# A change to a kernel

A Trainium2 kernel in raw Bass. Each change is traced through the code before it is run; then its result is given, and at the end why.

## The inputs

The reference program's inputs, by name, type and shape:

~~~text
x: float32 [6250, 64]
src: int32 [206250]
dst: int32 [206250]
edge_attr_4: float32 [206250, 4]
L0_gnn_WM: float32 [4, 128, 64]
L0_gnn_bM: float32 [4, 64]
L0_gnn_WU: float32 [4, 1216, 64]
L0_gnn_bU: float32 [4, 64]
L0_gnn_gamma_t: float32 [4, 64]
L0_gnn_beta_t: float32 [4, 64]
L0_gnn_Wmix: float32 [4, 64, 64]
L0_gnn_bmix: float32 [4, 64]
L0_gnn_gamma_o: float32 [4, 64]
L0_gnn_beta_o: float32 [4, 64]
~~~

## The kernel

This version passes the check below. Parts that the changes do not touch are left out, as marked.

~~~python
import math
from contextlib import ExitStack
import concourse.bass as bass
from concourse import mybir
F32, I32, I16, BF16 = mybir.dt.float32, mybir.dt.int32, mybir.dt.int16, mybir.dt.bfloat16
ALU = mybir.AluOpType
ACT = mybir.ActivationFunctionType
AX = mybir.AxisListType
ds = bass.ds
P = 128
N = 6250
E = 206250
D = 64
LAYERS = 4
AGGS = 6
DELTA = 2.5
EPS = 1e-5
HUGE = 3.0e38
NP = 125
TILES = 50
HALF = 25
FC = HALF * NP
BATCH = 4
BATCHES = -(-HALF // BATCH)
WIDE = BATCH * NP
STEPS = [slice(m * WIDE, min((m + 1) * WIDE, FC)) for m in range(BATCHES)]
BLOCK = 550
BLOCKS = E // BLOCK
SEARCHES = TILES + 1
PICKED = [0, 6, 17, 34, SEARCHES]
FOUND_FIRST = 40
ROUND = 64
WIN_STEP, WIN = 16, ROUND + 16
WINDOWS = E // WIN_STEP + 1
WIN_DIRECT = (E - WIN) // WIN_STEP + 1
TAIL0 = WIN_DIRECT * WIN_STEP
TAIL_REAL = E - TAIL0
TAIL = (WINDOWS - WIN_DIRECT - 1) * WIN_STEP + WIN
LIST = TILES * ROUND
CH = 482
NCH = 13
QP = CH * NCH
BLOCK_W = 9 * D // 2
RING = 5
STREAM, GROUPS = 5, TILES // RING
BLOCK_BITS = -(1 << 23) + 0xFF80
GB = RING * CH
EBLK = 3
VROWS = TILES // 2
SEL = 64 + VROWS - 1
RT = TILES
TT = RT + 1
DUMMY = RT
ACCW = 4 * D
# ... lines 55 to 73 left out
PLAN = planned()
ROUNDS = PLAN[0]
WIDTH = [sum(c > r for c in PLAN) for r in range(ROUNDS)]
FIRST = [sum(WIDTH[:r]) for r in range(ROUNDS + 1)]
STATIC = FIRST[ROUNDS]
GC, RING_G = 3, 5
BY_ROUND = [(r, t, min(GC, WIDTH[r] - t)) for r in range(ROUNDS) for t in range(0, WIDTH[r], GC)]
SPREAD = [(k + 0.5) / len(part) for part in ([g for g in BY_ROUND if g[2] > 1], [g for g in BY_ROUND if g[2] == 1])
          for k in range(len(part))]
COL_GROUPS = [g for _, g in sorted(zip(SPREAD, sorted(BY_ROUND, key=lambda g: g[2] == 1)))]
LEAD = [g for g in COL_GROUPS if g[1] >= HALF][:14]
COL_GROUPS = LEAD + [g for g in COL_GROUPS if g not in LEAD]
SLOT_COLS = [sum(w for _, _, w in COL_GROUPS[b::RING_G]) for b in range(RING_G)]
COL_SPAN = (56, 580)
AHEAD = 12
REST = RT * ROUND
BINS = ROUND + 4
COUNTING = P
BIG_TILES = -(-(E // (ROUND + 1)) // P)
BIG_GROUP = 4
BT = BINS * TILES
SCAN_CHUNKS = 8
SCAN = BT // SCAN_CHUNKS
PAY = D + 4
W_BB, W_U0, W_MIX, W_BM, W_U, W_COL = 0, 128, 256, 384, 448, 1024
W_ALL = W_COL + 6
C_BMIX, C_GT, C_BT, C_GO, C_BO, C_BU = (W_COL + i for i in range(6))
PAIRS = [(1, 2), (0, 5), (3, 4)]
M_GROUPS = [(0, 4, 8), (4, 10, 24), (10, 16, 32), (16, 23, 40), (23, HALF, TILES)]
REST_LOADS = 6 + 6 + 12 + 1
def batch_of(m):
    return m * BATCH, min(BATCH, HALF - m * BATCH)
def blocks_of(m):
    j0, n = batch_of(m)
    return [a * HALF + j for a in range(2) for j in range(j0, j0 + n)]
ORDER = [s for m in range(BATCHES) for s in blocks_of(m)]
BATCH_AT = [m for m in range(BATCHES) for _ in blocks_of(m)]
def build(nc, x, src, dst, WM, bM, WU, bU, gamma_t, beta_t, Wmix, bmix, gamma_o, beta_o, out):
    assert E == BLOCKS * BLOCK and BLOCKS <= 512 and N == NP * TILES
    assert BT == SCAN * SCAN_CHUNKS and SCAN <= 512 and QP >= N
    windows = nc.dram_tensor("windows", (WINDOWS, WIN), I32).ap()
    pos_d = nc.dram_tensor("pos_d", (RT * P, PAY), I32).ap()
    table = nc.dram_tensor("table", (N, 2 * D), F32).ap()
    left = nc.dram_tensor("left", (RT * P, ACCW), F32).ap()
    ohd = nc.dram_tensor("ohd", (NCH * GROUPS, NP + 1, GB), BF16).ap()
    vd = nc.dram_tensor("vd", (TILES, QP), BF16).ap()
    dense_d = nc.dram_tensor("dense_d", (2, P, QP), F32).ap()
# ... lines 121 to 124 left out
    with ExitStack() as ctx:
        def sb(name, shape, dt=F32):
            return ctx.enter_context(nc.sbuf_tensor(name, shape, dt))
        def sem(name):
            return ctx.enter_context(nc.semaphore(name))
        accL = sb("accL", [P, TT * ACCW])
        split = sb("split", [P, TILES, 3, 3 * D], BF16)
        RE = sb("RE", [P, (STREAM + 2) * GB // 2])
        scr = sb("scr", [P, 3136])
        hT = sb("hT", [P, FC])
        rows = sb("rows", [P, 16, 2 * D])
        lists = sb("lists", [P, RT * PAY], I32)
        CNT = sb("CNT", [P, RT])
        W = sb("W", [P, W_ALL])
        WAB = sb("WAB", [P, LAYERS, P])
        ident = sb("ident", [P, P])
        fold = sb("fold", [P, P])
        HD = sb("HD", [P, TILES, 2])
        AA = sb("AA", [P, TILES, 2])
        RDEN = sb("RDEN", [P, TILES])
# ... lines 145 to 159 left out
        aggb = sb("aggb", [P, 1536])
        bank = [ctx.enter_context(nc.psum_tensor(f"bank{i}", [P, 512], F32)) for i in range(8)]
        G, SB = [bank[2 + i] for i in range(RING)], bank[7]
        TPS, APS, UPS, BPS = [bank[0], bank[1]], [bank[2], bank[3]], [bank[4], bank[5]], [bank[6], bank[7]]
        HPS = [UPS[k][:, 6 * D:6 * D + NP] for k in range(2)]
        (c_nmu, c_std, c_rstd, c_scale, c_bias, c_zb, c_sum, c_sq, c_about, c_off, c_slope, c_var, c_shift_u, c_shift_o,
         tiny, epsc, oneh, kb, answers, none, least, most) = (col[:, k:k + 1] for k in range(22))
        n_all, n_quart = float(FC), FC / 4
        back = RE[:, :].bitcast(BF16)
        BK = [back[:, b * GB:(b + 1) * GB] for b in range(STREAM)]
        VB = [back[:, b * GB:(b + 1) * GB] for b in range(STREAM, STREAM + 2)]
# ... lines 171 to 173 left out
        HUT = scr[:, 0:FC]
        T = accL[:, 0:TILES * 2 * D].rearrange("p (a j f) -> p a j f", a=2, j=HALF)
        acc3 = accL[:, :].rearrange("p (t f) -> p t f", f=ACCW)
        OT = accL[:, 6500:6500 + FC]
        Z = accL[:, 9700:9700 + FC]
# ... lines 179 to 182 left out
        MT, ST = (flat_split[:, k * BLOCK_W * HALF:k * BLOCK_W * HALF + 2 * FC] for k in range(2))
        Lv = accL[:, 0:TILES * ACCW].rearrange("p (a j f) -> p a j f", a=2, j=HALF)
        agg = [aggb[:, k * 768:(k + 1) * 768].rearrange("p (a c f) -> p a c f", a=2, c=6) for k in range(2)]
        m2 = [accL[:, 4 * LIST + k * 128:4 * LIST + (k + 1) * 128].rearrange("p (a f) -> p a f", a=2) for k in range(2)]
        flat_rows = rows[:, :, :].rearrange("p k f -> p (k f)")
        aggT = [flat_rows[:, k * 375:(k + 1) * 375] for k in range(2)]
        SQ = flat_rows[:, 750:1006].rearrange("p (a f) -> p a f", a=2)
        mq = [flat_rows[:, 1006 + 256 * k:1262 + 256 * k].rearrange("p (a f) -> p a f", a=2) for k in range(2)]
        hu = [flat_rows[:, 1518 + 128 * k:1646 + 128 * k] for k in range(2)]
        BS = flat_rows[:, 1774:1902].rearrange("p (a f) -> p a f", a=2)
        tBD = bigbuf[:, 0:256].rearrange("p (a k f) -> p a k f", a=2, k=2)
# ... lines 194 to 196 left out
        XF = flat_split[:, 0:LIST].rearrange("p (a j f) -> p a j f", a=2, j=HALF)
        OUTB = flat_split[:, LIST:2 * LIST].rearrange("p (a j f) -> p a j f", a=2, j=HALF)
        used = [0]
        def small(n, dt=F32, parts=P):
            used[0] += n
            assert used[0] <= 3136
            v = scr[0:parts, used[0] - n:used[0]]
            return v if dt == F32 else v.bitcast(dt)
# ... lines 205 to 212 left out
        LEN = small(TILES)
# ... lines 214 to 223 left out
        SELW = small((SEL + P + 1) // 2).bitcast(BF16)
# ... lines 225 to 244 left out
        WINB = accL[:, w0:w0 + TILES * WIN].rearrange("p (t w) -> p t w", w=WIN).bitcast(I32)
        KA, KB = accL[:, 0:LIST], accL[:, LIST:2 * LIST]
        tmpA, tmpB = accL[:, 2 * LIST:3 * LIST], accL[:, 3 * LIST:4 * LIST]
        XN = flat_split[:, 0:LIST].rearrange("p (t f) -> p t f", f=D)
# ... lines 249 to 251 left out
        KF = flat_split[:, 2 * LIST:3 * LIST]
        code = flat_split[:, 0:LIST // 2].bitcast(BF16)
        half_w = (FC + 1) // 2
        EB = [RE[:, k * half_w:(k + 1) * half_w].bitcast(BF16) for k in range(EBLK)]
        VI = flat_split[:, LIST:LIST + FC].bitcast(I32)
        scale_v = row_i[:, 0:1].bitcast(F32)
        codeT, V = (RE[:, k * half_w:(k + 1) * half_w].bitcast(BF16) for k in (EBLK, EBLK + 1))
        PAYB = accL[:, 9600:9600 + TILES * PAY].bitcast(I32).rearrange("p (t f) -> p t f", f=PAY)
        listed_f = flat_split[:, 2 * LIST:3 * LIST]
        onehot = accL[:, 0:BT // 2].bitcast(BF16)
        before = accL[:, BT // 2:BT // 2 + BT]
# ... lines 263 to 270 left out
        names = (
# ... lines 272 to 278 left out
            "g_ready g_used dense_done s_evac m_staged st_m st_s "
            "kb_done big_v big_ready big_next big_found big_rows big_added big_reset "
            "gathered listed own_done paid idx_ready summed added tops masked joined lf_sc "
            "t_ps t_used mq_ready sq_done x_ready agg_a agg_v at_ps at_ev u_ps hu_done ht_ps hut_ev fin_v shift "
            "row_sum sq_rows row_var fold_ps root aff1 ws_done zb_done mix_ps z_done leaky ot_done shift_o aff2 "
            "normed r_done h_next ld_xf fin_ps fin_ev fin_st").split()
        S = {n: sem(n) for n in names}
        blk_s = [sem(f"found{i}") for i in range(7)]
        col_g = blk_s[0:RING_G]
        SEARCHED = [16 * len(range(b, SEARCHES, 7)) for b in range(RING_G)]
# ... lines 289 to 294 left out
        def wait(eng, s, value):
            wait_at(eng, s, value)
            if not isinstance(value, int):
                eng.sem_inc(S["passed"])
        def wait_at(eng, s, value):
            eng.wait_ge(S[s] if isinstance(s, str) else s, value)
        def chained(eng, name):
            n = [0]
            def step(ins):
                n[0] += 1
                ins.then_inc(S[name], 1)
                eng.wait_ge(S[name], n[0])
            return step
        block = ctx.enter_context(nc.Block())
        BIG_STEPS = 17
        @block.sync
        def _(sp):
            with nc.allow_non_contiguous_dma(reason="one sample of each block"):
                sp.dma_start(samples_i[0:1, :], bass.AP(dst.tensor, 0, [[E, 1], [BLOCK, BLOCKS]])).then_inc(S["ld_smp"], 16)
            sp.wait_ge(S["dve_c"], 1)
            for a in range(2):
# ... lines 316 to 318 left out
            sp.dma_start(tail_i[0:1, 0:TAIL_REAL], src[TAIL0:E].rearrange("(p f) -> p f", p=1)).then_inc(S["tail_ld"], 16)
            sp.dma_start(windows[0:even, :], bass.AP(src.tensor, 0, [[WIN_STEP, even], [1, WIN]])).then_inc(S["win_st"], 16)
            sp.dma_start(windows[even:WIN_DIRECT, :],
                         bass.AP(src.tensor, even * WIN_STEP, [[WIN_STEP, WIN_DIRECT - even], [1, WIN]])).then_inc(S["win_st"], 16)
# ... lines 323 to 338 left out
            def fetch_numbers(c, g, slot):
                if not isinstance(c, int) or c * GROUPS + g >= 2:
                    wait(sp, "cmp", c * GROUPS + g - 1)
                sp.dma_start(VB[slot][0:NP + 1, :].rearrange("p (k n) -> p k n", k=RING),
                             numbers[g:g + 1, :, ds(c * CH, CH)].to_broadcast([NP + 1, RING, CH])).then_inc(vb_ld[slot], 16)
            def fetch_after(c, g):
                if g + 2 < GROUPS:
                    fetch_numbers(c, g + 2, g % 2)
                else:
                    fetch_numbers(c + 1, g + 2 - GROUPS, g % 2)
            for g in range(2):
                fetch_numbers(0, g, g)
            def store_table(l, m):
                j0, n = batch_of(m)
                wait(sp, "tab_ready", l * BATCHES + m + 1)
                for a in range(2):
                    sp.dma_start(table3[:, a * HALF + j0:a * HALF + j0 + n, :], T[0:NP, a, j0:j0 + n, :]).then_inc(S["tab_st"], 16)
            def keep(g, b):
                wait(sp, "cmp", g + 1)
                sp.dma_start(ohd[ds(g, 1), :, :].rearrange("o p n -> (o p) n"), BK[b][0:NP + 1, :]).then_inc(oh_st[b], 16)
            def fetch(l, c, g, ahead):
                wait(sp, "dense_done", (l * NCH + c) * GROUPS + g + 2)
                sp.dma_start(BK[g % STREAM][0:NP + 1, :],
                             ohd[ds(ahead, 1), :, :].rearrange("o p n -> (o p) n")).then_inc(oh_ld[g % STREAM], 16)
            def blank_rows(l):
                wait(sp, "t_ps", l * HALF + 1)
                for k in range(3):
                    sp.dma_start(split[NP:NP + 1, :, k, 0:2 * D],
                                 blank_row[:, k * 2 * D:(k + 1) * 2 * D].unsqueeze(1).to_broadcast([1, TILES, 2 * D])).then_inc(S["blank"], 16)
# ... lines 368 to 406 left out
        def _(act):
# ... lines 408 to 436 left out
            with act.Fori(0, LAYERS) as l:
                def turned(m):
                    j0, n = batch_of(m)
                    wait(act, "a_ps", l * BATCHES + m + 1)
                    nc.scalar.copy(T[0:NP, :, j0:j0 + n, 0:D],
                                   G[m % RING][0:NP, 0:n * P].rearrange("p (j a f) -> p a j f", a=2, f=D)).then_inc(S["t_ev"], 1)
                def evacuate(c):
                    wait(act, "dense_done", (l * NCH + c + 1) * GROUPS + 1)
                    wait(act, "st_s", (l * NCH + c) * 16 + 16)
                    nc.scalar.copy(stS, SB[:, 0:CH]).then_inc(S["s_evac"], 1)
                def store_chunk(c):
                    wait(act, "s_evac", l * NCH + c + 2)
                    nc.scalar.dma_start(dense_d[1, :, ds(c * CH, CH)], stS).then_inc(S["st_s"], 16)
                    wait(act, "m_staged", l * NCH + c + 1)
                    nc.scalar.dma_start(dense_d[0, :, ds(c * CH, CH)], stM).then_inc(S["st_m"], 16)
                def table_part(m):
                    j0, n = batch_of(m)
                    wait(act, "t_ev", l * BATCHES + m + 1)
                    t4 = T[0:NP, :, j0:j0 + n, :]
                    nc.scalar.activation(t4[:, :, :, D:2 * D], t4[:, :, :, 0:D], ACT.Square).then_inc(S["tab_ready"], 1)
                    wait(act, "tab_ready", l * BATCHES + m + 1)
                    if m == 0:
                        wait(act, "blank", l * 48 + 48)
                    for a in range(2):
                        ins = nc.scalar.copy(spl[0:NP, a, j0:j0 + n, 0, D:3 * D], t4[:, a, :, :])
                    ins.then_inc(S["hi_done"], 1)
# ... lines 463 to 479 left out
                def clear_sums():
                    wait(act, "tab_st", (l + 1) * (32 * BATCHES))
                    wait(act, "hi_done", (l + 1) * BATCHES)
                    wait(act, "split_done", (l + 1) * BATCHES)
                    soon = acc3[:, 0:HALF, :]
                    for o, v, n in ((0, none, 2 * D), (2 * D, least, D), (3 * D, most, D)):
                        nc.scalar.copy(soon[:, :, o:o + n], v.unsqueeze(1).to_broadcast([P, HALF, n])).then_inc(S["acc_ready"], 1)
                def store_table(m):
                    j0, n = batch_of(m)
                    wait(act, "tab_ready", l * BATCHES + m + 1)
                    for a in range(2):
                        nc.scalar.dma_start(table3[:, a * HALF + j0:a * HALF + j0 + n, :], T[0:NP, a, j0:j0 + n, :]).then_inc(S["tab_st"], 16)
# ... lines 492 to 497 left out
                def load_dense(g):
                    j0, j1, after = M_GROUPS[g]
                    chunks = NCH - 1 if j1 * 2 * NP <= (NCH - 1) * CH else NCH
                    wait(act, "dense_done", (l * NCH + NCH - 1) * GROUPS + -(-after // RING) + 1)
                    wait(act, "st_m", (l * NCH + chunks) * 16 + 16)
                    wait(act, "st_s", (l * NCH + chunks) * 16 + 16)
                    r = slice(j0 * 2 * NP, j1 * 2 * NP)
                    for k, v in enumerate((MT, ST)):
                        nc.scalar.dma_start(v[:, r], dense_d[k, :, r]).then_inc(m_ld[g], 16)
# ... lines 507 to 521 left out
                def moments(j):
                    i = l * HALF + j
                    wait(act, "mq_ready", i + 1)
                    nc.scalar.activation(m2[j % 2][0:NP], mq[j % 2][0:NP, :, 0:D], ACT.Square).then_inc(S["sq_done"], 1)
                    wait(act, "x_ready", i + 1)
                    nc.scalar.activation(agg[j % 2][0:NP, :, 5, :], var0[0:NP], ACT.Relu).then_inc(S["agg_a"], 1)
                    wait(act, "agg_a", 2 * i + 1)
                    nc.scalar.activation(agg[j % 2][0:NP, :, 4, :], agg[j % 2][0:NP, :, 5, :], ACT.Sqrt, bias=tiny[0:NP, :]).then_inc(S["agg_a"], 1)
                def evacuate_features(j):
                    for k in range(2):
                        wait(act, "at_ps", 2 * (l * HALF + j) + k + 1)
                        if j >= 1:
                            wait(act, "u_ps", l * HALF + j)
                        nc.scalar.copy(aggT[k], APS[k][:, 0:3 * NP]).then_inc(S["at_ev"], 1)
                def turn(j):
                    i = l * HALF + j
                    if j * NP < 2 * CH <= (j + 1) * NP:
                        wait(act, "st_m", (l + 1) * (16 * NCH) + 16)
                        wait(act, "st_s", (l + 1) * (16 * NCH) + 16)
                    wait(act, "ht_ps", i + 1)
                    nc.scalar.activation(HUT[:, j * NP:(j + 1) * NP], HPS[j % 2], ACT.Identity, bias=W[:, C_BU:C_BU + 1],
                                         accum_out=sums_u[:, j:j + 1]).then_inc(S["hut_ev"], 1)
                def square(j):
                    wait(act, "hut_ev", l * HALF + j + 1)
                    if j == 0:
                        nc.scalar.mul(c_shift_u, sums_u[:, 0:1], -1.0 / NP).then_inc(S["shift"], 1)
                        wait(act, "shift", l + 1)
                    return nc.scalar.activation(junk, HUT[:, j * NP:(j + 1) * NP], ACT.Square, bias=c_shift_u,
                                                accum_out=sqs_u[:, j:j + 1])
# ... lines 551 to 553 left out
                for j in range(HALF):
                    if j + 2 < HALF:
                        moments(j + 2)
                    if j >= 1:
                        turn(j - 1)
                    if j + 1 < HALF:
                        evacuate_features(j + 1)
                    if j >= 1:
                        square(j - 1)
                turn(HALF - 1)
                square(HALF - 1).then_inc(S["sq_rows"], 1)
                def root(n, scale2):
                    wait(act, "fold_ps", l * 5 + 3 * n + 2)
                    nc.scalar.activation(c_std, bank[7][:, 0:1], ACT.Sqrt, bias=epsc, scale=scale2 / N).then_inc(S["root"], 1)
                root(0, 1.0 / N)
                wait(act, "zb_done", l + 1)
                for m in range(BATCHES + 2):
                    if m < BATCHES:
                        r = STEPS[m]
                        wait(act, "mix_ps", l * BATCHES + m + 1)
                        nc.scalar.activation(Z[:, r], bank[m % 4][:, 0:r.stop - r.start], ACT.Identity, bias=c_zb).then_inc(S["z_done"], 1)
                    if m < 2:
                        continue
# ... lines 577 to 585 left out
                for r in STEPS[0:3]:
                    nc.scalar.activation(OT[:, r], OT[:, r], ACT.Relu, bias=c_bias, scale=c_scale).then_inc(S["r_done"], 1)
        @block.gpsimd
        def _(pool):
# ... lines 590 to 621 left out
            with pool.Fori(0, LAYERS) as l:
                cleared = [0]
                def cleared_by(ins):
                    cleared[0] += 1
                    ins.then_inc(S["cleared"], 1)
                    wait(pool, "cleared", l * 3 + cleared[0])
# ... lines 628 to 634 left out
                NG = len(COL_GROUPS)
# ... lines 636 to 678 left out
        def _(dve):
# ... lines 680 to 682 left out
            def as3(v):
                return v.rearrange("p (t j) -> p t j", j=ROUND)
# ... lines 685 to 707 left out
            def pick_blocks(g):
                dve.wait_ge(S["c1_ps"], PICKED[g + 1])
                r = slice(PICKED[g], PICKED[g + 1])
                step(nc.vector.tensor_scalar(c1[:, r], c1[:, r], 0.5, 0.5 * BLOCKS - 1.0, ALU.mult, ALU.add))
                step(nc.vector.tensor_scalar(c1[:, r], c1[:, r], 0.0, None, ALU.max))
                nc.vector.tensor_copy(blki[:, r], c1[:, r]).then_inc(S["c1_done"], 1)
# ... lines 714 to 762 left out
            def found_windows(i0, i1):
                r = slice(i0, i1)
                dve.wait_ge(S["c2_done"], min(i1 + 1, SEARCHES))
                step(nc.vector.scalar_tensor_tensor(rp[:, r], c1[:, r], float(BLOCK), c2[:, r], ALU.mult, ALU.add))
                r = slice(i0, min(i1, TILES))
                step(nc.vector.tensor_copy(start_i[:, r], rp[:, r]))
                nc.vector.tensor_scalar(win_i[:, r], start_i[:, r], 4, None, ALU.arith_shift_right).then_inc(S["win_ready"], 1)
# ... lines 770 to 823 left out
            def rounded(o):
                step(nc.vector.tensor_scalar(o, o, half_up, None, ALU.add))
                step(nc.vector.tensor_scalar(o, o, -half_up, None, ALU.add))
# ... lines 827 to 873 left out
            def of_block():
                k = made[0]
                s = ORDER[k]
                if k == 0:
                    dve.wait_ge(S["codes_ev"], BATCHES)
                if k >= EBLK:
                    dve.wait_ge(S["e_used"], k - EBLK + 1)
                nc.vector.tensor_scalar(EB[k % EBLK][:, 0:2 * half_w], codeT[:, 0:2 * half_w], 2.0 ** (s - 61), 2.0 ** (s - 62),
                                        ALU.min, ALU.max).then_inc(S["e_ready"], 1)
                made[0] += 1
            stage = [0]
            def between():
                stage[0] += 1
                while made[0] < TILES and made[0] * 14 < (stage[0] - 7) * TILES:
                    of_block()
# ... lines 889 to 954 left out
            def further_rounds(l):
                nc.vector.memset(kb, float(ROUND)).then_inc(S["kb_done"], 1)
                wait(dve, "kb_done", (l * (more + 1)) + 1)
                with dve.Fori(0, more) as k:
                    with dve.Fori(0, BIG_TILES) as t:
                        n = (l * more + k) * BIG_TILES + t
                        count = [0]
                        def step(ins):
                            count[0] += 1
                            ins.then_inc(S["big_v"], 1)
                            wait(dve, "big_v", n * BIG_STEPS + count[0])
# ... lines 966 to 988 left out
                        with dve.Fori(0, ROUND // BIG_GROUP) as q:
# ... lines 990 to 992 left out
                            for c in range(BIG_GROUP):
# ... lines 994 to 999 left out
                                nc.vector.tensor_tensor(accL[:, ds(o + 3 * D, D)], accL[:, ds(o + 3 * D, D)], row[:, 0:D],
                                                        ALU.min).then_inc(S["big_added"], 1)
                        wait(dve, "big_reset", n + 1)
                    nc.vector.tensor_scalar(kb, kb, float(ROUND), None, ALU.add).then_inc(S["kb_done"], 1)
                    wait(dve, "kb_done", l * (more + 1) + k + 2)
                wait(dve, "big_added", (l * more + more) * (BIG_TILES * ROUND) + 1)
            n_step = [0]
            STEPS_ALL = 3 * BATCHES + 12 + 6 * HALF
            def counted(l):
                def step(ins):
                    n_step[0] += 1
                    ins.then_inc(S["cls"], 1)
                    wait(dve, "cls", l * STEPS_ALL + n_step[0])
                return step
            def dense_part(l, numbers, chunks):
                step = counted(l)
                def parts(m):
# ... lines 1017 to 1033 left out
                    ins.then_inc(S["split_done"], 1)
                def greatest(n, k, first=False):
                    wait_at(dve, "g_ready", n + k + 1)
                    wait_at(dve, "g_used", n + k + RING - 1)
                    if first:
                        nc.vector.tensor_copy(accM[k % 2], G[k % RING][:, 0:CH]).then_inc(S["g_used"], 1)
                    else:
                        nc.vector.tensor_tensor(accM[k % 2], accM[k % 2], G[k % RING][:, 0:CH], ALU.max).then_inc(S["g_used"], 1)
                def close_chunk(c):
                    wait(dve, "g_used", (l * NCH + c + 1) * TILES + RING)
                    wait(dve, "st_m", (l * NCH + c) * 16 + 16)
                    nc.vector.tensor_tensor(stM, accM[0], accM[1], ALU.max).then_inc(S["m_staged"], 1)
                def compare(g):
                    b = g % STREAM
                    dve.wait_ge(vb_ld[g % 2], 16 * (g // 2 + 1))
                    if g >= STREAM:
                        dve.wait_ge(S["dense_done"], g - STREAM + 2)
                        dve.wait_ge(oh_st[b], 16 * (g // STREAM))
                    nc.vector.tensor_scalar(BK[b][0:NP + 1, :], VB[g % 2][0:NP + 1, :], answers[0:NP + 1, :], None,
                                            ALU.is_equal).then_inc(S["cmp"], 1)
# ... lines 1054 to 1072 left out
                NG = len(COL_GROUPS)
# ... lines 1074 to 1092 left out
                def columns_at(first, last):
                    done, due = 0, {}
                    for g, (_, _, w) in enumerate(COL_GROUPS):
                        done += w
                        k = first + done * (last - first) // STATIC
                        for part in range(3):
                            due.setdefault(k + part, []).append((g, part))
                    return due
# ... lines 1101 to 1137 left out
            def node_part(l):
# ... lines 1139 to 1141 left out
                def begun(ins):
                    n_step[0] += 1
                    ins.then_inc(S["cls"], 1)
                def settled():
                    wait(dve, "cls", l * STEPS_ALL + n_step[0])
                def gather_up(j):
                    i = l * HALF + j
                    q = j % 2
                    g = agg[q][0:NP]
                    lj = Lv[0:NP, :, j, :]
                    tp = TPS[q][0:NP, :].rearrange("p (s a f) -> p s a f", s=2, a=2)
                    bp = BPS[q][0:NP, 0:P].rearrange("p (a f) -> p a f", a=2)
                    hd = HD[:, :, :].rearrange("p (a j) k -> p a j k", a=2)[0:NP, :, j, :]
                    rd = RDEN[:, :].rearrange("p (a j) -> p a j", a=2)[0:NP, :, j]
                    if j % 5 == 0:
                        wait(dve, l_ld[j // 5], l * 32 + 32)
                    wait(dve, "t_ps", i + 2)
                    if j >= 1:
                        wait(dve, "agg_v", i)
                    if j >= 2:
                        wait(dve, "at_ps", 2 * (i - 1))
                    sqv_, bs, td = SQ[0:NP], BS[0:NP], tBD[0:NP]
                    b4 = [NP, 2, 2, D]
                    begun(nc.vector.tensor_tensor(sqv_, tp[:, 1], lj[:, :, 0:2 * D], ALU.add))
                    nc.vector.tensor_tensor(g[:, :, 0, :], tp[:, 0, :, D:2 * D], lj[:, :, 2 * D:3 * D], ALU.max)
                    settled()
                    nc.vector.tensor_tensor(mq[q][0:NP], sqv_, bcast(rd.unsqueeze(2), [NP, 2, 2 * D]), ALU.mult).then_inc(S["mq_ready"], 1)
                    begun(nc.vector.tensor_tensor(bs, bp, bcast(W[0:NP, W_BM:W_BM + D].unsqueeze(1), [NP, 2, D]), ALU.add))
                    nc.vector.scalar_tensor_tensor(g[:, :, 1, :], tp[:, 0, :, 0:D], -1.0, lj[:, :, 3 * D:4 * D], ALU.mult,
                                                   ALU.min).then_inc(S["t_used"], 1)
                    settled()
                    begun(nc.vector.tensor_tensor(td, bcast(bs.unsqueeze(2), b4), bcast(hd.unsqueeze(3), b4), ALU.mult))
                    wait(dve, "sq_done", i + 1)
                    nc.vector.tensor_tensor(var0[0:NP], mq[q][0:NP, :, D:2 * D], m2[q][0:NP], ALU.subtract).then_inc(S["x_ready"], 1)
                    wait(dve, "t_used", i + 1)
                    settled()
                    begun(nc.vector.tensor_tensor(g[:, :, 0:2, :], g[:, :, 0:2, :], bcast(td[:, :, 0:1, :], b4), ALU.add))
                    nc.vector.tensor_tensor(g[:, :, 2, :], mq[q][0:NP, :, 0:D], td[:, :, 0, :], ALU.add)
                    nc.vector.tensor_tensor(g[:, :, 3, :], sqv_[:, :, 0:D], td[:, :, 1, :], ALU.add)
                    settled()
                    nc.vector.tensor_tensor(g[:, :, 0:2, :], g[:, :, 0:2, :],
                                            bcast(hd[:, :, 0:1].unsqueeze(3), b4), ALU.mult).then_inc(S["agg_v"], 1)
                def scale(j):
                    i = l * HALF + j
                    q = j % 2
                    up = UPS[q][0:NP, 0:384].rearrange("p (a s f) -> p a s f", a=2, s=3)
                    wait(dve, "u_ps", i + 1)
                    if j >= 2:
                        wait(dve, "ht_ps", i - 1)
                    h = hu[q][0:NP, :].rearrange("p (a f) -> p a f", a=2)
                    pr = tBD[0:NP]
                    aa = AA[:, :, :].rearrange("p (a j) k -> p a j k", a=2)[0:NP, :, j, :]
                    wait(dve, "agg_v", l * HALF + min(j + 3, HALF))
                    step(nc.vector.tensor_tensor(pr, up[:, :, 1:3, :], bcast(aa.unsqueeze(3), [NP, 2, 2, D]), ALU.mult))
                    step(nc.vector.tensor_tensor(h, pr[:, :, 0, :], pr[:, :, 1, :], ALU.add))
                    nc.vector.tensor_tensor(h, h, up[:, :, 0, :], ALU.add).then_inc(S["hu_done"], 1)
                gather_up(0)
                gather_up(1)
                for j in range(HALF):
                    if j + 2 < HALF:
                        gather_up(j + 2)
                    scale(j)
                def norm(n, sums_n, sqs_n, c_shift, scale2, gam, bet):
                    step(nc.vector.tensor_reduce(c_sum, sums_n, AX.X, ALU.add))
                    dve.sem_inc(S["row_sum"])
                    wait(dve, "sq_rows", l * 2 + n + 1)
                    nc.vector.scalar_tensor_tensor(c_about, c_shift, n_all, c_sum, ALU.mult, ALU.add)
                    nc.vector.tensor_reduce(c_sq, sqs_n, AX.X, ALU.add)
                    wait(dve, "fold_ps", l * 5 + 3 * n + 1)
                    step(nc.vector.tensor_scalar(c_nmu, bank[7][:, 0:1], -1.0 / N, None, ALU.mult))
                    step(nc.vector.tensor_scalar(c_off, c_nmu, c_shift, 2.0, ALU.subtract, ALU.mult))
                    step(nc.vector.scalar_tensor_tensor(c_slope, c_off, n_quart, c_about, ALU.mult, ALU.add))
                    nc.vector.scalar_tensor_tensor(c_var, c_slope, c_off, c_sq, ALU.mult, ALU.add).then_inc(S["row_var"], 1)
                    wait(dve, "root", l * 2 + n + 1)
                    step(nc.vector.reciprocal(c_rstd, c_std))
                    step(nc.vector.tensor_scalar(c_scale, c_rstd, W[:, gam:gam + 1], math.sqrt(scale2), ALU.mult, ALU.mult))
                    return nc.vector.scalar_tensor_tensor(c_bias, c_nmu, c_scale, W[:, bet:bet + 1], ALU.mult, ALU.add)
                wait(dve, "hut_ev", (l + 1) * HALF)
                norm(0, sums_u[:, :], sqs_u[:, :], c_shift_u, 1.0 / N, C_GT, C_BT).then_inc(S["aff1"], 1)
                WS = bigbuf[:, 0:P]
                nc.vector.tensor_scalar(WS, W[:, W_MIX:W_MIX + P], c_scale, None, ALU.mult).then_inc(S["ws_done"], 1)
                wait(dve, "fold_ps", l * 5 + 3)
                nc.vector.tensor_tensor(c_zb, bank[7][:, 0:1], W[:, C_BMIX:C_BMIX + 1], ALU.add).then_inc(S["zb_done"], 1)
                for m in range(BATCHES + 1):
                    if m < BATCHES:
# ... lines 1227 to 1265 left out
        def _(pe):
# ... lines 1267 to 1309 left out
            def fold_rows(value, ready, count):
                wait(pe, ready, count)
                nc.tensor.matmul(bank[7][:, 0:1], fold[:, :], value, start=True, stop=True).then_inc(S["fold_ps"], 1)
            def layer(l, stored):
                def sources():
                    for m in range(BATCHES):
                        j0, n = batch_of(m)
                        wait(pe, "h_next", l * BATCHES + m + 1)
                        if m >= RING:
                            wait(pe, "t_ev", l * BATCHES + m - RING + 1)
                        for j in range(j0, j0 + n):
                            o = (j - j0) * P
                            ins = nc.tensor.matmul(G[m % RING][0:NP, o:o + P], hT[:, j * NP:(j + 1) * NP],
                                                   WAB[:, ds(l, 1), :].rearrange("p l n -> p (l n)"), start=True, stop=True)
                        ins.then_inc(S["a_ps"], 1)
                def chunk(c, first, stored):
                    n = (l * NCH + c) * TILES
                    def columns_of(k, rows):
                        b = (k // RING) % STREAM
                        return BK[b][0:rows, (k % RING) * CH:(k % RING + 1) * CH]
                    def products(k):
                        for q in range(3):
                            ins = nc.tensor.matmul(G[k % RING][:, 0:CH], split[0:NP + 1, ORDER[k], q, 0:2 * D], columns_of(k, NP + 1),
                                                   start=q == 0, stop=q == 2)
                        ins.then_inc(S["g_ready"], 1)
                    def sums(k):
                        for q in range(3):
                            ins = nc.tensor.matmul(SB[:, 0:CH], split[0:NP, ORDER[k], q, D:3 * D], columns_of(k, NP),
                                                   start=k == 0 and q == 0, stop=k == TILES - 1 and q == 2)
                        if k % RING == RING - 1:
                            ins.then_inc(S["dense_done"], 1)
                    for k in range(TILES):
                        if k % RING == 0:
                            if stored:
                                wait_at(pe, oh_ld[(k // RING) % STREAM], (l * NCH + c) * (16 * GROUPS // STREAM) + 16 * (k // RING // STREAM) + 16)
                            else:
                                wait_at(pe, "cmp", c * GROUPS + k // RING + 1)
# ... lines 1347 to 1367 left out
                def columns(j):
                    i = l * HALF + j
                    q = j % 2
                    for g, (j0, _, _) in enumerate(M_GROUPS):
                        if j == j0:
                            wait(pe, m_ld[g], l * 32 + 32)
                    if j >= 2:
                        wait(pe, "t_used", i - 1)
                    for k, v in enumerate((MT, ST)):
                        for a in range(2):
                            nc.tensor.transpose(TPS[q][0:NP, (2 * k + a) * P:(2 * k + a + 1) * P],
                                                v[:, (2 * j + a) * NP:(2 * j + a + 1) * NP], ident[:, :])
                    nc.tensor.matmul(BPS[q][0:NP, 0:P], hT[:, j * NP:(j + 1) * NP], W[:, W_BB:W_BB + P],
                                     start=True, stop=True).then_inc(S["t_ps"], 1)
                def features(j):
                    i = l * HALF + j
                    wait(pe, "agg_v", i + 1)
                    wait(pe, "agg_a", 2 * i + 2)
                    for a in range(2):
                        if j >= 1:
                            wait(pe, "at_ev", 2 * (i - 1) + a + 1)
                        for c in range(3):
                            ins = nc.tensor.transpose(APS[a][:, c * NP:(c + 1) * NP],
                                                      agg[j % 2][0:NP, a, 2 * c:2 * c + 2, :], id125)
                        ins.then_inc(S["at_ps"], 1)
                def update(j):
                    i = l * HALF + j
                    if j >= 2:
                        wait(pe, "hut_ev", i - 1)
                    for a in range(2):
                        wait(pe, "at_ev", 2 * i + a + 1)
                        u = UPS[j % 2][0:NP, a * 192:(a + 1) * 192]
                        for c in range(3):
                            nc.tensor.matmul(u, aggT[a][:, c * NP:(c + 1) * NP], W[:, W_U + c * 192:W_U + (c + 1) * 192],
                                             start=a == 0 and c == 0, stop=False, skip_group_check=True)
                        ins = nc.tensor.matmul(u[:, 0:D], hT[:, j * NP:(j + 1) * NP], W[:, W_U0 + a * D:W_U0 + (a + 1) * D],
                                               start=False, stop=a == 1, skip_group_check=True)
                    ins.then_inc(S["u_ps"], 1)
                def back(j):
                    i = l * HALF + j
                    wait(pe, "hu_done", i + 1)
                    nc.tensor.transpose(HPS[j % 2], hu[j % 2][0:NP, :], id125).then_inc(S["ht_ps"], 1)
                columns(0)
                columns(1)
                features(0)
                for j in range(HALF):
                    if j + 2 < HALF:
                        columns(j + 2)
                    update(j)
                    if j >= 1:
                        back(j - 1)
                    if j + 1 < HALF:
                        features(j + 1)
                back(HALF - 1)
                fold_rows(c_sum, "row_sum", l * 2 + 1)
                fold_rows(c_var, "row_var", l * 2 + 1)
                wait(pe, "aff1", l + 1)
                nc.tensor.matmul(bank[7][:, 0:1], W[:, W_MIX:W_MIX + P], c_bias, start=True, stop=True).then_inc(S["fold_ps"], 1)
                wait(pe, "ws_done", l + 1)
                for m, r in enumerate(STEPS):
                    if m >= 4:
                        wait(pe, "z_done", l * BATCHES + m - 3)
                    nc.tensor.matmul(bank[m % 4][:, 0:r.stop - r.start], bigbuf[:, 0:P], HUT[:, r], start=True, stop=True).then_inc(S["mix_ps"], 1)
            layer(0, False)
            with pe.Fori(1, LAYERS) as l:
# ... lines 1433 to 1436 left out
            for j in range(HALF):
                if j >= 2:
                    pe.wait_ge(S["fin_ev"], j - 1)
                nc.tensor.transpose(bank[j % 2][0:NP, 0:P], hT[:, j * NP:(j + 1) * NP], ident[:, :]).then_inc(S["fin_ps"], 1)
_INS = ["x", "src", "dst", "WM", "bM", "WU", "bU", "gamma_t", "beta_t", "Wmix", "bmix", "gamma_o", "beta_o"]
def kernel(**inputs):
# ... lines 1443 to 1447 left out
    for name in _INS:
        a = np.ascontiguousarray(inputs[name if name in ("x", "src", "dst") else "L0_gnn_" + name])
        arrays[f"in_{name}"] = a
        args.append(nc.dram_tensor(f"in_{name}", a.shape, mybir.dt.from_np(a.dtype), kind="ExternalInput").ap())
    out = nc.dram_tensor("out_x", (N, D), F32, kind="ExternalOutput").ap()
# ... lines 1453 to 1456 left out
~~~

## The check

Each version is built for the chip and then run in the instruction-level simulator with its race detector on. The run must end, and the outputs must be finite and agree with the reference within bounds. A version can fail by a data race, a semaphore race, a deadlock, NaN or inf, wrong values, a read of memory that it has not written, or a refusal by the build. The simulator fills memory that was never written with NaN and refuses most reads of bytes that still belong to an earlier tile.

## Change 1, to the kernel above

~~~diff
--- before.py
+++ after.py
@@ -162,6 +162,7 @@
         G, SB = [bank[2 + i] for i in range(RING)], bank[7]
         TPS, APS, UPS, BPS = [bank[0], bank[1]], [bank[2], bank[3]], [bank[4], bank[5]], [bank[6], bank[7]]
         HPS = [UPS[k][:, 6 * D:6 * D + NP] for k in range(2)]
+        FPS = [[b[:, 0:3 * NP] for b in APS], [b[:, P:P + 3 * NP] for b in BPS]]
         (c_nmu, c_std, c_rstd, c_scale, c_bias, c_zb, c_sum, c_sq, c_about, c_off, c_slope, c_var, c_shift_u, c_shift_o,
          tiny, epsc, oneh, kb, answers, none, least, most) = (col[:, k:k + 1] for k in range(22))
         n_all, n_quart = float(FC), FC / 4
@@ -185,7 +186,9 @@
         agg = [aggb[:, k * 768:(k + 1) * 768].rearrange("p (a c f) -> p a c f", a=2, c=6) for k in range(2)]
         m2 = [accL[:, 4 * LIST + k * 128:4 * LIST + (k + 1) * 128].rearrange("p (a f) -> p a f", a=2) for k in range(2)]
         flat_rows = rows[:, :, :].rearrange("p k f -> p (k f)")
-        aggT = [flat_rows[:, k * 375:(k + 1) * 375] for k in range(2)]
+        spare = RE[:, STREAM * GB // 2:]
+        aggT = [[v[:, k * 3 * NP:(k + 1) * 3 * NP] for k in range(2)] for v in (flat_rows, spare)]
+        scaled = spare[:, 6 * NP:6 * NP + 256].rearrange("p (a k f) -> p a k f", a=2, k=2)
         SQ = flat_rows[:, 750:1006].rearrange("p (a f) -> p a f", a=2)
         mq = [flat_rows[:, 1006 + 256 * k:1262 + 256 * k].rearrange("p (a f) -> p a f", a=2) for k in range(2)]
         hu = [flat_rows[:, 1518 + 128 * k:1646 + 128 * k] for k in range(2)]
@@ -279,7 +282,7 @@
             "g_ready g_used dense_done s_evac m_staged st_m st_s "
             "kb_done big_v big_ready big_next big_found big_rows big_added big_reset "
             "gathered listed own_done paid idx_ready summed added tops masked joined lf_sc "
-            "t_ps t_used mq_ready sq_done x_ready agg_a agg_v at_ps at_ev u_ps hu_done ht_ps hut_ev fin_v shift "
+            "t_ps t_used mq_ready sq_done x_ready agg_a agg_v at_ps at_ev u_ps scaled hu_done ht_ps hut_ev fin_v shift "
             "row_sum sq_rows row_var fold_ps root aff1 ws_done zb_done mix_ps z_done leaky ot_done shift_o aff2 "
             "normed r_done h_next ld_xf fin_ps fin_ev fin_st").split()
         S = {n: sem(n) for n in names}
@@ -530,9 +533,9 @@
                 def evacuate_features(j):
                     for k in range(2):
                         wait(act, "at_ps", 2 * (l * HALF + j) + k + 1)
-                        if j >= 1:
-                            wait(act, "u_ps", l * HALF + j)
-                        nc.scalar.copy(aggT[k], APS[k][:, 0:3 * NP]).then_inc(S["at_ev"], 1)
+                        if j >= 2:
+                            wait(act, "u_ps", l * HALF + j - 1)
+                        nc.scalar.copy(aggT[j % 2][k], FPS[j % 2][k]).then_inc(S["at_ev"], 1)
                 def turn(j):
                     i = l * HALF + j
                     if j * NP < 2 * CH <= (j + 1) * NP:
@@ -554,11 +557,10 @@
                 for j in range(HALF):
                     if j + 2 < HALF:
                         moments(j + 2)
-                    if j >= 1:
-                        turn(j - 1)
                     if j + 1 < HALF:
                         evacuate_features(j + 1)
                     if j >= 1:
+                        turn(j - 1)
                         square(j - 1)
                 turn(HALF - 1)
                 square(HALF - 1).then_inc(S["sq_rows"], 1)
@@ -1004,7 +1006,7 @@
                     wait(dve, "kb_done", l * (more + 1) + k + 2)
                 wait(dve, "big_added", (l * more + more) * (BIG_TILES * ROUND) + 1)
             n_step = [0]
-            STEPS_ALL = 3 * BATCHES + 12 + 6 * HALF
+            STEPS_ALL = 3 * BATCHES + 12 + 4 * HALF
             def counted(l):
                 def step(ins):
                     n_step[0] += 1
@@ -1144,7 +1146,28 @@
                     ins.then_inc(S["cls"], 1)
                 def settled():
                     wait(dve, "cls", l * STEPS_ALL + n_step[0])
-                def gather_up(j):
+                def scale(j, part):
+                    i = l * HALF + j
+                    q = j % 2
+                    up = UPS[q][0:NP, 0:384].rearrange("p (a s f) -> p a s f", a=2, s=3)
+                    h = hu[q][0:NP, :].rearrange("p (a f) -> p a f", a=2)
+                    pr = scaled[0:NP]
+                    aa = AA[:, :, :].rearrange("p (a j) k -> p a j k", a=2)[0:NP, :, j, :]
+                    if part == 0:
+                        wait(dve, "u_ps", i + 1)
+                        nc.vector.tensor_tensor(pr, up[:, :, 1:3, :], bcast(aa.unsqueeze(3), [NP, 2, 2, D]), ALU.mult).then_inc(S["scaled"], 1)
+                    elif part == 1:
+                        if j >= 2:
+                            wait(dve, "ht_ps", i - 1)
+                        wait(dve, "scaled", 2 * i + 1)
+                        nc.vector.tensor_tensor(h, pr[:, :, 0, :], pr[:, :, 1, :], ALU.add).then_inc(S["scaled"], 1)
+                    else:
+                        wait(dve, "scaled", 2 * i + 2)
+                        nc.vector.tensor_tensor(h, h, up[:, :, 0, :], ALU.add).then_inc(S["hu_done"], 1)
+                def gather_up(j, earlier=None):
+                    def between(part):
+                        if earlier is not None:
+                            scale(earlier, part)
                     i = l * HALF + j
                     q = j % 2
                     g = agg[q][0:NP]
@@ -1164,15 +1187,18 @@
                     b4 = [NP, 2, 2, D]
                     begun(nc.vector.tensor_tensor(sqv_, tp[:, 1], lj[:, :, 0:2 * D], ALU.add))
                     nc.vector.tensor_tensor(g[:, :, 0, :], tp[:, 0, :, D:2 * D], lj[:, :, 2 * D:3 * D], ALU.max)
+                    between(0)
                     settled()
                     nc.vector.tensor_tensor(mq[q][0:NP], sqv_, bcast(rd.unsqueeze(2), [NP, 2, 2 * D]), ALU.mult).then_inc(S["mq_ready"], 1)
                     begun(nc.vector.tensor_tensor(bs, bp, bcast(W[0:NP, W_BM:W_BM + D].unsqueeze(1), [NP, 2, D]), ALU.add))
                     nc.vector.scalar_tensor_tensor(g[:, :, 1, :], tp[:, 0, :, 0:D], -1.0, lj[:, :, 3 * D:4 * D], ALU.mult,
                                                    ALU.min).then_inc(S["t_used"], 1)
+                    between(1)
                     settled()
                     begun(nc.vector.tensor_tensor(td, bcast(bs.unsqueeze(2), b4), bcast(hd.unsqueeze(3), b4), ALU.mult))
                     wait(dve, "sq_done", i + 1)
                     nc.vector.tensor_tensor(var0[0:NP], mq[q][0:NP, :, D:2 * D], m2[q][0:NP], ALU.subtract).then_inc(S["x_ready"], 1)
+                    between(2)
                     wait(dve, "t_used", i + 1)
                     settled()
                     begun(nc.vector.tensor_tensor(g[:, :, 0:2, :], g[:, :, 0:2, :], bcast(td[:, :, 0:1, :], b4), ALU.add))
@@ -1181,26 +1207,15 @@
                     settled()
                     nc.vector.tensor_tensor(g[:, :, 0:2, :], g[:, :, 0:2, :],
                                             bcast(hd[:, :, 0:1].unsqueeze(3), b4), ALU.mult).then_inc(S["agg_v"], 1)
-                def scale(j):
-                    i = l * HALF + j
-                    q = j % 2
-                    up = UPS[q][0:NP, 0:384].rearrange("p (a s f) -> p a s f", a=2, s=3)
-                    wait(dve, "u_ps", i + 1)
-                    if j >= 2:
-                        wait(dve, "ht_ps", i - 1)
-                    h = hu[q][0:NP, :].rearrange("p (a f) -> p a f", a=2)
-                    pr = tBD[0:NP]
-                    aa = AA[:, :, :].rearrange("p (a j) k -> p a j k", a=2)[0:NP, :, j, :]
-                    wait(dve, "agg_v", l * HALF + min(j + 3, HALF))
-                    step(nc.vector.tensor_tensor(pr, up[:, :, 1:3, :], bcast(aa.unsqueeze(3), [NP, 2, 2, D]), ALU.mult))
-                    step(nc.vector.tensor_tensor(h, pr[:, :, 0, :], pr[:, :, 1, :], ALU.add))
-                    nc.vector.tensor_tensor(h, h, up[:, :, 0, :], ALU.add).then_inc(S["hu_done"], 1)
                 gather_up(0)
                 gather_up(1)
+                gather_up(2)
                 for j in range(HALF):
-                    if j + 2 < HALF:
-                        gather_up(j + 2)
-                    scale(j)
+                    if j + 3 < HALF:
+                        gather_up(j + 3, j)
+                    else:
+                        for part in range(3):
+                            scale(j, part)
                 def norm(n, sums_n, sqs_n, c_shift, scale2, gam, bet):
                     step(nc.vector.tensor_reduce(c_sum, sums_n, AX.X, ALU.add))
                     dve.sem_inc(S["row_sum"])
@@ -1384,25 +1399,25 @@
                     wait(pe, "agg_v", i + 1)
                     wait(pe, "agg_a", 2 * i + 2)
                     for a in range(2):
-                        if j >= 1:
-                            wait(pe, "at_ev", 2 * (i - 1) + a + 1)
+                        if j >= 2:
+                            wait(pe, "at_ev", 2 * (i - 2) + a + 1)
                         for c in range(3):
-                            ins = nc.tensor.transpose(APS[a][:, c * NP:(c + 1) * NP],
+                            ins = nc.tensor.transpose(FPS[j % 2][a][:, c * NP:(c + 1) * NP],
                                                       agg[j % 2][0:NP, a, 2 * c:2 * c + 2, :], id125)
                         ins.then_inc(S["at_ps"], 1)
-                def update(j):
+                def update(j, a):
                     i = l * HALF + j
-                    if j >= 2:
+                    if a == 0 and j >= 2:
                         wait(pe, "hut_ev", i - 1)
-                    for a in range(2):
-                        wait(pe, "at_ev", 2 * i + a + 1)
-                        u = UPS[j % 2][0:NP, a * 192:(a + 1) * 192]
-                        for c in range(3):
-                            nc.tensor.matmul(u, aggT[a][:, c * NP:(c + 1) * NP], W[:, W_U + c * 192:W_U + (c + 1) * 192],
-                                             start=a == 0 and c == 0, stop=False, skip_group_check=True)
-                        ins = nc.tensor.matmul(u[:, 0:D], hT[:, j * NP:(j + 1) * NP], W[:, W_U0 + a * D:W_U0 + (a + 1) * D],
-                                               start=False, stop=a == 1, skip_group_check=True)
-                    ins.then_inc(S["u_ps"], 1)
+                    wait(pe, "at_ev", 2 * i + a + 1)
+                    u = UPS[j % 2][0:NP, a * 192:(a + 1) * 192]
+                    for c in range(3):
+                        nc.tensor.matmul(u, aggT[j % 2][a][:, c * NP:(c + 1) * NP], W[:, W_U + c * 192:W_U + (c + 1) * 192],
+                                         start=a == 0 and c == 0, stop=False, skip_group_check=True)
+                    ins = nc.tensor.matmul(u[:, 0:D], hT[:, j * NP:(j + 1) * NP], W[:, W_U0 + a * D:W_U0 + (a + 1) * D],
+                                           start=False, stop=a == 1, skip_group_check=True)
+                    if a:
+                        ins.then_inc(S["u_ps"], 1)
                 def back(j):
                     i = l * HALF + j
                     wait(pe, "hu_done", i + 1)
@@ -1413,11 +1428,12 @@
                 for j in range(HALF):
                     if j + 2 < HALF:
                         columns(j + 2)
-                    update(j)
+                    update(j, 0)
+                    if j + 1 < HALF:
+                        features(j + 1)
+                    update(j, 1)
                     if j >= 1:
                         back(j - 1)
-                    if j + 1 < HALF:
-                        features(j + 1)
                 back(HALF - 1)
                 fold_rows(c_sum, "row_sum", l * 2 + 1)
                 fold_rows(c_var, "row_var", l * 2 + 1)
~~~

### Trace

1. The hunks, in order.
- `FPS` adds feature slots: even j uses banks 2 and 3, columns 0:375; odd j uses banks 6 and 7 (`BPS`), columns 128:503.
- `aggT` becomes two pairs, the second in `spare`, the tail of `RE`; the buffer `scaled` follows it.
- A semaphore `scaled` is added.
- `evacuate_features` waits on `u_ps` one update older and reads `FPS[j % 2][k]`.
- On the scalar engine, `turn(j-1)` moves behind `evacuate_features(j+1)`.
- `STEPS_ALL` goes from `6 * HALF` to `4 * HALF`.
- `scale` is split in three parts run inside `gather_up(j + 3, j)`; `gather_up(2)` joins the prologue.
- `features` waits on `at_ev` two steps back; `update` is split by `a`, with `features(j+1)` between its halves and `back(j-1)` last.

2. Shapes and space. `GB` = 5·482 = 2410, so `RE` is 7·1205 = 8435 words wide and `spare` starts at 6025 with 2410 words. `aggT[1]` takes 0:750 and `scaled` 750:1006, so both fit. `FPS[1]` ends at 128 + 375 = 503 of 512 columns, inside one bank. `spare` is the old `VB`, whose printed users are `fetch_numbers` and `compare`; both serve layer 0's one-hots, made before its node part. Later layers load stored one-hots into `BK`. Nothing printed writes `spare` during a node part, although parts of `dense` are left out.

3. Is the new `STEPS_ALL` right? `gather_up` has four `begun` calls: `sqv_`, `bs`, `td` and `g[0:2]`. The old `scale` had two `step` calls, now counted on `scaled`. Thus 6·HALF becomes 4·HALF, and the other terms are untouched. The count agrees.

4. Can `scale` read its own results early? Part 0 makes `scaled` 2i+1; part 1 waits for 2i+1 and makes 2i+2; part 2 waits for 2i+2 before reading `h`. For i = 0 the values are 1 and 2; for i = 99 they are 199 and 200. `pr` is rewritten by the next part 0 only after the previous part 1 was awaited by part 2. `hu[q]` is rewritten after `wait(dve, "ht_ps", i - 1)`, hence after `back(j-2)`. Closed by these waits.

5. Does the order deadlock? At j = 1, vector runs `gather_up(3, 0)`: it needs `t_ps` from `columns(3)`, which opens tensor's trip 1, `at_ps` from `features(1)` in trip 0, and `u_ps` 1 from `update(0, 1)` in trip 0. Its `sq_done` comes from `moments(3)`, first in scalar's trip 1, needing only the `mq_ready` sent before. Then `hu_done` 1 frees `back(0)`, last in tensor's trip 1, and `turn(0)` comes after `evacuate_features(2)`, whose `features(2)` needs `agg_v` 3 and `at_ev` 3, given earlier. A middle trip, j = 12, has `back(11)` needing `gather_up(14, 11)`, which needs `columns(14)`, already issued, and `moments(14)`, preceded by `turn(10)` from `back(10)` in trip 11. On the last trips j = 22 to 24 the three parts run straight, needing `u_ps` and `ht_ps` i−1 only. No cycle appears.

6. Are the reused buffers protected? Scalar writes `aggT[j % 2]` after `u_ps` l·25 + j − 1, which is the end of `update(j-2)`. `features(j)` waits for `at_ev` of j−2 before rewriting a slot. `agg[0]` in `gather_up(2)` waits for `at_ps` 2(i−1), the end of `features(0)`. Ranges in `UPS` stay guarded by `hut_ev`. Addresses are ordered.

7. Does splitting `update` disturb accumulation? Its `start` clears bits in bank 4 or 5 only. Between the halves, `features(j+1)` writes banks 2, 3, 6 or 7. The second half's first matmul finds clear bits in columns 192:384 and overwrites. Closed.

8. Does `FPS[1]` keep its banks to one engine at a time? The bias matmul goes to `BPS[q][0:NP, 0:P]`: bank 6 for even j, bank 7 for odd j, columns 0:128. Vector reads it in `begun(nc.vector.tensor_tensor(bs, bp, ...))`. Feature columns start at 128, so bytes do not overlap. The Trainium skill's PSUM page, however, says that a TensorE write and a VectorE or ScalarE access to one bank and quadrant at once collide even on disjoint columns, and asks for guarding by bank.

9. The trip j = 0 with banks. Tensor: `columns(2)` fills bank 6 columns 0:128 and raises `t_ps`; `update(0, 0)`; `features(1)` transposes for a = 0 into `FPS[1][0]`, bank 6, columns 128:503. `features(1)` waits for `agg_v` of `gather_up(1)`, `agg_a` of `moments(1)`, and no `at_ev` since j < 2. Vector, directly after `gather_up(1)`, runs `gather_up(2)`, which reads `bp` in bank 6. Its opening waits are `t_ps`, `agg_v` of `gather_up(1)` and `at_ps` of `features(0)`. Neither side waits for the other: `features(1)` does not wait for `t_used` of `gather_up(2)`, and `gather_up(2)` does not wait for `at_ps` of `features(1)`. Both are released by the same `agg_v`. The partitions are 0:125 and all 128, so quadrants coincide.

10. A second pair: scalar's `evacuate_features(1)` reads bank 7 through `FPS[1][1]`. Tensor goes on to `update(0, 1)`, which waits only for `at_ev` of step 0, then `columns(3)`, whose matmul writes bank 7 after `t_used` of `gather_up(1)`. Nothing makes `columns(3)` wait for the second `at_ev` of step 1. A third pair is scalar's read of bank 6 for step 1 beside vector's `bp` read for step 2. These recur at every odd j.

11. Did the earlier version share banks this way? Its features lay in banks 2 and 3, which no other engine reads in the node part but scalar, with `at_ev` waits per bank. `HPS` shares a bank with `up`, but `u_ps`, `hu_done`, `ht_ps` and `hut_ev` order its users in the node part. So the unordered sharing is new.

12. Weighing: counts, waits on addresses, space and progress hold. What remains is banks 6 and 7, used by tensor, vector and scalar with no semaphore between them, first at `features(1)` against `gather_up(2)`. The lack of order is certain; actual overlap depends on timing, and a checker that compared only bytes would let it through. The forecast is a PSUM bank conflict, reported as a race.

Verdict before the run: it fails with a data race (chance of passing: 27 in 100).

### Result

The version failed with a data race.

~~~text
PsumBankConflict: PSUM bank conflict (core 0): DVE READ(bank6) and the earlier PE WRITE(bank6) both use PSUM bank 6, partitions 0-31, and nothing orders them: the earlier instruction is PE instruction #4371 and engine DVE is only synchronized with PE instructions through #4364.
Prior Instruction I-21343 :  PE Matmult out=[dt.float32@bank6_set+378:[[512, 128], [1, 125]]] in=[dt.float32@ident_set:[[128, 125], [1, 125]], dt.float32@aggb_set+1024:[[1536, 125], [1, 128]]] start_tensor_calc=True stop_tensor_calc=True is_transpose=True tile_size=(128, 128) tile_position=(0, 0)  update:S[at_ps]++1
Current Instruction I-11015 : DVE TensorTensor out=[dt.float32@rows_set+1774:[[2048, 125], [1, 128]]] in=[dt.float32@bank6_set:[[512, 125], [1, 128]], dt.float32@W_set+384:[[1030, 125], [0, 2], [1, 64]]] op=AluOpType.add  update:S[cls]++1
~~~

## Trying a fix

Steps 8 to 10 already found this. The PE transpose into `bank6_set+378` is `FPS[1][0]` at c = 2, 128 + 250, and the DVE read of `bank6_set` is `bp`. PE #4371 lies past #4364, the last one ordered. Both banks need semaphore order.

~~~diff
--- before.py
+++ after.py
@@ -1389,4 +1389,6 @@
                     if j >= 2:
                         wait(pe, "t_used", i - 1)
+                    if j >= 3 and j % 2 == 1:
+                        wait(pe, "at_ev", 2 * (i - 1))
                     for k, v in enumerate((MT, ST)):
                         for a in range(2):
@@ -1399,4 +1401,6 @@
                     wait(pe, "agg_v", i + 1)
                     wait(pe, "agg_a", 2 * i + 2)
+                    if j % 2 == 1:
+                        wait(pe, "t_used", i + 2)
                     for a in range(2):
                         if j >= 2:
~~~

For odd j, `features(j)` now follows the `bp` read of step j+1 in bank 6, and `columns(j)` follows both evacuations of step j−2, which frees bank 7. The even `columns(j)` already follows `update(j-3, 1)`. No cycle appears: step j+1 needs only `features(j-1)` and `update(j-2, 1)`, and the awaited evacuations precede the turns that need later tensor work. Left-out users of `spare` remain a smaller risk. Chance of passing: 82 in 100.

The patched version passed the check.

The run confirms that the two waits order banks 6 and 7; neither was run alone, nor was the patched version on a chip. They cure the fault and give up some permitted overlap: `columns(j)` now waits before its four transposes, though only the bias matmul uses bank 7. The forecast's "needs only" is false: step j+1 also needs `columns(j+1)` and, from j = 5, `back(j-4)` through `ht_ps`. The tensor engine issues both before `features(j)`, so they close no cycle.

## Why change 1 failed

The deciding rule comes from the message and the Trainium skill's PSUM page: two engines must be ordered per bank and quadrant, whatever the addresses. Before the change banks 6 and 7 held no features, and `t_ps` and `t_used` ordered their bias users.

A chip would be harmed when the accesses overlap: that page reports a collision error and wrong data for colliding reads, disjoint columns included (not run here).

The trace in hindsight. The forecast was right. Step 9 decided it, naming the likely pair and the shared `agg_v`.

Step 5 is false in "needs `agg_v` 3 and `at_ev` 3": for j = 2 in layer 0 the new lines wait for `at_ev` 1 and 2. The value 3 belongs to `update(1, 0)`, issued just before. Its opening "At j = 1, vector runs `gather_up(3, 0)`" is also false: `gather_up(j + 3, j)` with those arguments is the vector loop's trip j = 0; trip 1 is that of the tensor engine's `columns(3)` and of the scalar engine's `moments(3)`.

Step 10 is false in "These recur at every odd j" for its second pair: at j = 23 `columns(25)` does not exist, since `HALF` is 25. Its third pair is false, because it is ordered: on the scalar engine `evacuate_features(1)` follows `moments(2)`, which waits for the `x_ready` of `gather_up(2)`, and vector sends that only after the `settled()` that covers its `bp` read.

Step 12 says too much in "with no semaphore between them": `t_ps`, `t_used` and `at_ps` order many of the accesses to banks 6 and 7, and only some pairs were left without order.

Step 10's second pair was not reported. The patched version orders it with the new `at_ev` wait in `columns`. The result settles step 12's doubt about a byte-only check. Step 2 rested partly on left-out lines of `dense`.

To carry over. When a change puts new data into the unused columns of a PSUM bank, list every engine that touches that bank and quadrant, and check that each pair of accesses from different engines is ordered, by one semaphore or by a chain of semaphores and program order; disjoint columns do not replace that order.
